# A change to a kernel

A Trainium2 kernel in raw Bass. Each change is traced through the code before it is run; then its result is given, and at the end why.

## The inputs

The reference program's inputs, by name, type and shape:

~~~text
x: float32 [6250, 256]
src: int32 [106250]
dst: int32 [106250]
L0_gnn_W_gcn: float32 [256, 64]
L0_gnn_b_gcn: float32 [64]
L0_gnn_W_out: float32 [64, 256]
L0_gnn_b_out: float32 [256]
L0_mix_w_qkv: float32 [256, 768]
L0_mix_b_qkv: float32 [768]
L0_mix_kln_g: float32 [32]
L0_mix_kln_b: float32 [32]
L0_mix_vln_g: float32 [32]
L0_mix_vln_b: float32 [32]
L0_mix_w1: float32 [256, 256]
L0_mix_b1: float32 [256]
L0_mix_w2: float32 [256, 256]
L0_mix_b2: float32 [256]
L0_ffn_Wr: float32 [256, 8]
L0_ffn_br: float32 [8]
L0_ffn_W1: float32 [8, 256, 256]
L0_ffn_b1: float32 [8, 256]
L0_ffn_g1: float32 [8, 256]
L0_ffn_be1: float32 [8, 256]
L0_ffn_m1: float32 [8, 256]
L0_ffn_v1: float32 [8, 256]
L0_ffn_W2: float32 [8, 256, 256]
L0_ffn_b2: float32 [8, 256]
L0_ffn_g2: float32 [8, 256]
L0_ffn_be2: float32 [8, 256]
L0_ffn_m2: float32 [8, 256]
L0_ffn_v2: float32 [8, 256]
L0_ffn_Wo: float32 [8, 256, 256]
L0_ffn_bo: float32 [8, 256]
L1_gnn_W: float32 [256, 256]
L1_gnn_att_src: float32 [8, 32]
L1_gnn_att_dst: float32 [8, 32]
L1_gnn_bias: float32 [256]
L1_mix_w_qkv: float32 [256, 1536]
L1_mix_w_out: float32 [512, 256]
L1_mix_b_out: float32 [256]
L1_ffn_W_gat: float32 [256, 16]
L1_ffn_att_src: float32 [4, 4]
L1_ffn_att_dst: float32 [4, 4]
L1_ffn_b_gat: float32 [16]
L1_ffn_ln_gamma: float32 [16]
L1_ffn_ln_beta: float32 [16]
L1_ffn_W1: float32 [4, 256, 512]
L1_ffn_b1: float32 [4, 512]
L1_ffn_W2: float32 [4, 512, 256]
L1_ffn_b2: float32 [4, 256]
L1_ffn_edge_index: int32 [2, 131072]
~~~

## The kernel

This version passes the check below. Parts that the changes do not touch are left out, as marked.

~~~python
import math
from contextlib import ExitStack
import concourse.bass as bass
from concourse import mybir
F32 = mybir.dt.float32
BF16 = mybir.dt.bfloat16
I32 = mybir.dt.int32
U32 = mybir.dt.uint32
ALU = mybir.AluOpType
ACT = mybir.ActivationFunctionType
AXX = mybir.AxisListType.X
ENG = mybir.EngineType
P = 128
N = 6250
D = 256
C = D // P
W = -(-N // P)
NP = W * P
TPI = 7
ITER = W // TPI
TOK = TPI * P
HALF = TOK // 2
assert W % TPI == 0 and HALF <= 512
HEADS = 8
# ... lines 25 to 31 left out
GROW = GH * GC + GH
E0, E1 = 8, 4
HID1 = 512
FH, FC = 4, 4
# ... lines 36 to 62 left out
    def sb(self, name, shape, dt=F32):
        return self.ctx.enter_context(self.nc.sbuf_tensor(f"{self.tag}_{name}", shape, dt, side=self.side))
    def ps(self, name, shape, dt=F32):
        return self.ctx.enter_context(self.nc.psum_tensor(f"{self.tag}_{name}", shape, dt))
    def sem(self, name):
        self.sems.append(self.nc.alloc_semaphore(f"{self.tag}_{name}"))
        return self.sems[-1]
class Steps:
    def __init__(self, eng, sem, start=0):
        self.eng, self.sem, self.n = eng, sem, start
# ... lines 73 to 104 left out
class Norm:
    def __init__(self, f, R, sets=1, small=False):
        self.R, self.sets = R, sets
        self.stats = f.sb("stats", [P, TPI, 6])
        self.mv = f.sb("mv", [P, TPI, 2])
        self.var = f.sb("var", [P, TPI])
        self.std = f.sb("std", [P, TPI])
        self.rstd = f.sb("rstd", [P, TPI])
        if not small:
            self.xn = f.sb("xn", [P, TPI, D])
            self.xt = f.sb("xt", [P, sets * TPI, C, P])
        self.pt = f.ps("pt", [P, 2, 512])
        self.s_stat, self.s_mv, self.s_var, self.s_std, self.s_rstd = (
            f.sem(n) for n in ("stat", "mv", "var", "std", "rstd"))
        self.s_seen = f.sem("seen")
        self.s_xn, self.s_tp, self.s_xt, self.s_xr = (f.sem(n) for n in ("xn", "tp", "xt", "xr"))
# ... lines 121 to 124 left out
    def tile_statistics(self, v, i, j):
        v.bn_stats(self.stats[:, j], xtile(self.R, TPI * i + j)).then_inc(self.s_stat, 1)
    def aggregate(self, v, i):
        v.wait_ge(self.s_stat, TPI * i + TPI)
        v.sem_inc(self.s_seen, 1)
        for j in range(TPI):
            v.bn_aggr(self.mv[:, j], self.stats[:, j]).then_inc(self.s_mv, 1)
        v.wait_ge(self.s_mv, TPI * i + TPI)
        v.tensor_scalar(self.var[:, :], self.mv[:, :, 1], LN_EPS, None, ALU.add).then_inc(self.s_var, 1)
    def normalise(self, v, i):
        R = self.R
        v.wait_ge(self.s_std, i + 1)
        v.reciprocal(self.rstd[:, :], self.std[:, :]).then_inc(self.s_rstd, 1)
        v.wait_ge(self.s_rstd, i + 1)
        v.wait_ge(self.s_tp, TPI * i)
        for j in range(TPI):
            v.tensor_scalar(self.xn[:, j], xtile(R, TPI * i + j), self.mv[:, j, 0:1], self.rstd[:, j:j + 1],
                            ALU.subtract, ALU.mult).then_inc(self.s_xn, 1)
# ... lines 143 to 147 left out
    def scalar_root(self, a, i):
        a.wait_ge(self.s_var, i + 1)
        a.activation(self.std[:, :], self.var[:, :], ACT.Sqrt).then_inc(self.s_std, 1)
    def place(self, i, j):
        return j if self.sets == 1 else TPI * (i % self.sets) + j
    def scalar_copy(self, a, i, j, keep=None):
        a.wait_ge(self.s_tp, TPI * i + j + 1)
        src = self.pt[:, j % 2, 0:C * P].rearrange("p (c t) -> p c t", c=C)
        if keep is None:
            a.activation(self.xt[:, self.place(i, j)], src, ACT.Copy).then_inc(self.s_xt, 1)
            a.sem_inc(self.s_xr, 1)
            return
        a.activation(self.xt[:, self.place(i, j)], src, ACT.Copy).then_inc(self.s_xt, 1)
        place = self.R.XT[:, :, :].rearrange("p c (w t) -> p c w t", t=P)[:, :, bass.ds(keep, 1), :]
        a.activation(place.rearrange("p c a t -> p c (a t)"), src, ACT.Copy).then_inc(self.s_xr, 1)
    def tensor(self, t, i, j):
        t.wait_ge(self.s_xn, TPI * i + j + 1)
# ... lines 165 to 167 left out
        mm.then_inc(self.s_tp, 1)
# ... lines 169 to 193 left out
class Prelude:
# ... lines 195 to 198 left out
    KV = 2 * HEADS * HC0
# ... lines 200 to 204 left out
    def store(cls, R, lo, n):
        return R.XT[:, :, :].rearrange("p c n -> p (c n)")[:, lo:lo + n]
# ... lines 207 to 209 left out
    def __init__(self, f, nc, R, A):
        self.nc, self.R, self.A = nc, R, A
        self.GROUPS = Stage1.first()
        self.wkv = self.weights(R)
        at = C * self.KV
# ... lines 215 to 230 left out
        self.std = f.sb("std", [P, 2, 2 * HEADS])
# ... lines 232 to 240 left out
        self.s_xt = [f.sem(f"xt{k}") for k in range(self.XTB)]
        self.s_c, self.s_kvp, self.s_kc, self.s_sq, self.s_red, self.s_var, self.s_std, self.s_k1, self.s_kv = (
            f.sem(n) for n in ("c", "kvp", "kc", "sq", "red", "var", "std", "k1", "kv"))
# ... lines 244 to 293 left out
        R = self.R
# ... lines 295 to 331 left out
    def scalar(self, a):
        R = self.R
        def taken(n):
# ... lines 335 to 341 left out
            a.activation(kc[:, self.HALFKV:self.KROW].rearrange("p (b e) -> p b e", e=self.VCOL)[:, :, 0:P],
                         src[:, self.HALFKV:self.KV].rearrange("p (b e) -> p b e", e=P), ACT.Copy).then_inc(self.s_kc, 1)
# ... lines 344 to 346 left out
        def root(n):
            a.wait_ge(self.s_var, n + 1)
            a.activation(self.std[:, n % 2], self.ssum[:, n % 2], ACT.Sqrt).then_inc(self.s_std, 1)
# ... lines 350 to 357 left out
    def vector(self, v):
        R = self.R
# ... lines 360 to 377 left out
        def variance(n):
            v.wait_ge(self.s_sq, n + 1)
            if n >= 2:
                v.wait_ge(self.s_std, n - 1)
# ... lines 382 to 385 left out
        def weigh(n):
            v.wait_ge(self.s_std, n + 1)
# ... lines 388 to 434 left out
class Front:
# ... lines 436 to 439 left out
    J = -(-GSLOTS // P)
    TILE_AT = HALVES - W
    COUNT_AT, KEYS_AT, RANKS_AT, PLACES_AT, SLOTS_AT, SPLIT_AT = 34, 36, 38, 40, 42, 50
    def __init__(self, f, nc, R, A):
        self.nc, self.R, self.A = nc, R, A
        J = self.J
        assert self.HALVES * self.BAT == GB and self.TILE_AT >= 1
        self.nm = Norm(f, R, self.SETS, small=True)
        self.wkv = Prelude.weights(R)
        at = C * Prelude.KV
        self.nm.xn = Prelude.store(R, at, TPI * D).rearrange("p (j d) -> p j d", j=TPI)
        at += TPI * D
        self.nm.xt = Prelude.store(R, at, self.SETS * TPI * C * P).rearrange("p (j c t) -> p j c t", j=self.SETS * TPI, c=C)
# ... lines 453 to 459 left out
        self.lo = f.sb("lo", [P, GB], BF16)
        self.hi = f.sb("hi", [P, GB], BF16)
# ... lines 462 to 469 left out
        self.std = f.sb("dstd", [P, W])
        self.wext = f.sb("wext", [P, C, GCN])
# ... lines 472 to 500 left out
        self.pext = f.ps("pext", [P, 2, 512])
# ... lines 502 to 509 left out
        self.s_w, self.s_kv, self.s_ep, self.s_ec, self.s_tab, self.s_xa = (
            f.sem(n) for n in ("w", "kv", "ep", "ec", "tab", "xa"))
        self.s_out = [f.sem(f"out{k}") for k in range(self.TABS)]
        self.s_xd = [f.sem(f"xd{j}") for j in range(self.SETS * TPI)]
# ... lines 514 to 526 left out
    def sync(self, s):
        A, R, nm = self.A, self.R, self.nm
        s.dma_start(self.di[:, :], A.gdst_t).then_inc(self.s_loaded, 16)
        s.dma_start(self.si[:, :], A.gsrc_t).then_inc(self.s_loaded, 16)
        for i in range(ITER):
            lo, hi = TPI * i, min(TPI * (i + 1), W - 1)
            s.dma_start(R.X[:, lo:hi, :], A.x[lo * P:hi * P, :].rearrange("(t p) d -> p t d", p=P)).then_inc(self.s_x[i], 16)
            if i == 1:
                s.dma_start(self.wext[:, :, :], rows(A.gcn_w)).then_inc(self.s_w, 16)
# ... lines 536 to 539 left out
        for n in range(W):
            i, j = divmod(n, TPI)
            s.wait_ge(nm.s_xt, n + 1)
            s.dma_start(R.xtd[n:n + 1, :, :].rearrange("a p d -> p (a d)"),
                        nm.xt[:, nm.place(i, j)].rearrange("p c t -> p (c t)")).then_inc(self.s_xd[nm.place(i, j)], 16)
# ... lines 545 to 551 left out
        for i in range(ITER):
            s.wait_ge(self.s_tab, i + 1)
            s.dma_start(R.tab0[i * TOK:(i + 1) * TOK, :].rearrange("(t p) d -> p t d", p=P), self.tabt[:, i % self.TABS])\
                .then_inc(self.s_out[i % self.TABS], 16)
        s.wait_ge(self.s_rout, 16)
        s.wait_ge(self.s_wout, 32)
        for k in range(self.TABS):
            s.wait_ge(self.s_out[k], 16 * ((ITER + self.TABS - 1 - k) // self.TABS))
        for k in range(self.SETS):
            for j in range(TPI):
                s.wait_ge(self.s_xd[nm.place(k, j)], 16 * ((ITER + self.SETS - 1 - k) // self.SETS))
    def pool(self, g):
        R, nm = self.R, self.nm
# ... lines 565 to 570 left out
    def tensor(self, t):
        R, nm = self.R, self.nm
# ... lines 573 to 578 left out
        def tile(n):
# ... lines 580 to 584 left out
            if n >= 2:
                t.wait_ge(self.s_ec, n - 1)
# ... lines 587 to 589 left out
            mm.then_inc(self.s_ep, 1)
# ... lines 591 to 618 left out
    def scalar(self, a):
        R, nm = self.R, self.nm
# ... lines 621 to 628 left out
        def taken(n):
            a.wait_ge(self.s_ep, n + 1)
            a.activation(self.xw[:, n, :], self.pext[:, n % 2, 0:GCN], ACT.Copy).then_inc(self.s_ec, 1)
        def normalise(i, j):
            if i >= ITER:
                return
            n = TPI * i + j
            a.wait_ge(nm.s_rstd, i + 1)
            if i:
                a.wait_ge(nm.s_tp, n - TPI + 1)
            a.activation(nm.xn[:, j], R.X[:, n, :], ACT.Identity, bias=R.less[:, n:n + 1],
                         scale=nm.rstd[:, j:j + 1]).then_inc(nm.s_xn, 1)
# ... lines 641 to 645 left out
        for n in range(W):
            i, j = divmod(n, TPI)
            if i >= self.SETS:
                a.wait_ge(self.s_ep, TPI * (i - self.SETS) + j + 1)
                a.wait_ge(self.s_xd[nm.place(i, j)], 16 * (i // self.SETS))
# ... lines 651 to 663 left out
        a.activation(self.std[:, :], self.std[:, :], ACT.Sqrt).then_inc(self.s_rooted, 1)
        def cast(i, k):
            if 0 <= i < ITER:
                x = self.xw[:, TPI * i:TPI * (i + 1), :]
                if k == 0:
                    a.wait_ge(self.s_scaled, i + 1)
                    if i >= self.TABS:
                        a.wait_ge(self.s_out[i % self.TABS], 16 * (i // self.TABS))
# ... lines 672 to 678 left out
    def vector(self, v):
        R, nm, J, last = self.R, self.nm, self.J, W - 1
# ... lines 681 to 695 left out
        def rates(i):
            v.wait_ge(nm.s_std, i + 1)
            v.wait_ge(nm.s_xn, TPI * i)
            st.then(v.reciprocal(nm.rstd[:, :], nm.std[:, :]))
            st.then(v.tensor_scalar(R.more[:, TPI * i:TPI * (i + 1)], nm.rstd[:, :], 1.0, None, ALU.add))
            v.scalar_tensor_tensor(R.less[:, TPI * i:TPI * (i + 1)], nm.mv[:, :, 0], -1.0, nm.rstd[:, :], ALU.mult, ALU.mult)\
                .then_inc(nm.s_rstd, 1)
# ... lines 703 to 794 left out
        def cut(i, k):
            if 0 <= i < ITER:
# ... lines 797 to 799 left out
                if k == 0:
                    v.tensor_tensor(x, x, part[0], ALU.subtract).then_inc(self.s_less, 1)
                else:
                    v.tensor_tensor(part[2], x, part[1], ALU.subtract).then_inc(self.s_tab, 1)
# ... lines 804 to 812 left out
        st.then(v.tensor_copy(self.lo[:, :], self.part[:, :]))
        st.then(v.tensor_scalar(self.part[:, :], self.si[:, :], 7, None, ALU.arith_shift_right))
        st.then(v.tensor_copy(self.hi[:, :], self.part[:, :]))
# ... lines 816 to 845 left out
        st.then(v.tensor_scalar(self.std[:, :], self.deg[:, 0:W], 1.0, None, ALU.max))
# ... lines 847 to 850 left out
        st.then(v.reciprocal(R.nsrc[:, :], self.std[:, :]))
        v.wait_ge(self.s_ec, W)
# ... lines 853 to 910 left out
def xtile(R, n):
    return R.X[:, bass.ds(n, 1), :].rearrange("p a d -> p (a d)")
class RouterSort:
    LOG, FREE = 17, 10
    SUB = [(k, b) for k in range(1, LOG + 1) for b in range(k - 1, -1, -1)]
    FIRST = FREE * (FREE + 1) // 2
    PIECE = 8
    UNIT1 = 1 + -(-FIRST // PIECE)
    COUNT0 = UNIT1 + 3 * (LOG - FREE)
    COUNTS = 8
    TOTAL = COUNT0 + (W - 1) // COUNTS
    KEEP = TOTAL + 2
    def __init__(self, f, nc, R, A):
        self.nc, self.R, self.A = nc, R, A
# ... lines 925 to 931 left out
        self.s_rec, self.s_part, self.s_step, self.s_piece, self.s_back, self.s_cnt, self.s_out = (
            f.sem(n) for n in ("srec", "spart", "sstep", "spiece", "sback", "scnt", "sout"))
    @classmethod
    def span(cls, u):
        if u < cls.UNIT1:
            lo = cls.PIECE * (u - 1)
            return max(lo, 0), max(min(lo + cls.PIECE, cls.FIRST), 0)
        k, part = divmod(u - cls.UNIT1, 3)
        lo = cls.FIRST + sum(cls.FREE + n for n in range(1, k + 1))
        if part == 0:
            return lo, lo + k + 1
        lo += k + 1 + (part - 1) * (cls.FREE // 2)
        return lo, lo + cls.FREE // 2
# ... lines 945 to 956 left out
    def sync_store(self, s):
        last = len(self.SUB)
        s.wait_ge(self.s_piece, self.COUNT0)
        s.dma_start(self.R.fkeys.rearrange("(p b) e -> p (b e)", p=P),
                    self.key[self.where(last, self.COUNT0)][:, :].bitcast(I32)).then_inc(self.s_out, 16)
        s.wait_ge(self.s_out, 16)
# ... lines 963 to 1015 left out
    def quarter(self, u, part, lo, hi):
        at, of = (max(part - 2, 0), 2) if self.turns(u) else (part, 4)
        if self.turns(u) and part < 2:
            return range(0)
        return range(lo + (hi - lo) * at // of, lo + (hi - lo) * (at + 1) // of)
    def vector(self, v, st, u, part):
# ... lines 1022 to 1031 left out
        elif self.COUNT0 <= u < self.TOTAL:
            lo = 1 + self.COUNTS * (u - self.COUNT0)
            for w in self.quarter(u, part, lo, lo + self.COUNTS):
# ... lines 1035 to 1045 left out
class Stage1:
# ... lines 1047 to 1061 left out
    def groups(cls, u):
        mark, at = cls.need(0), 0
        for n in range(1, ITER):
            end = E0 * (n - 1) + 6
            if u < end:
                lo = mark + (cls.need(n) - mark) * (u - at) // (end - at)
                return lo, mark + (cls.need(n) - mark) * (u + 1 - at) // (end - at)
# ... lines 1069 to 1071 left out
    def share(cls, u, k):
        lo, hi = cls.groups(u)
        return range(lo + (hi - lo) * k // 4, lo + (hi - lo) * (k + 1) // 4)
# ... lines 1075 to 1079 left out
    def uses(self):
# ... lines 1081 to 1083 left out
        out = coming(0, "mix", 4) + coming(0, "ht", 2) + coming(0, "y", PAIRS) + coming(0, "xt", PAIRS)
        out += coming(0, "lg", 1)
        for c in range(ITER):
            more = c + 1 < ITER
            for e in range(E0):
# ... lines 1089 to 1100 left out
                if e == 7 and more:
                    out += coming(c + 1, "xt", PAIRS) + coming(c + 1, "lg", 1)
        return out
    def __init__(self, f, nc, R, A):
        self.nc, self.R, self.A = nc, R, A
# ... lines 1106 to 1108 left out
        store = R.XT[:, :, :].rearrange("p c n -> p (c n)")
        size = E0 * C * D
        def weights(k):
            return store[:, k * size:(k + 1) * size].rearrange("p (e c d) -> p e c d", e=E0, c=C)
# ... lines 1113 to 1129 left out
        self.hid = f.sb("hid", [P, C, TOK])
# ... lines 1131 to 1134 left out
        self.mv = f.sb("mv", [P, TPI, 2])
        self.var = f.sb("var", [P, TPI])
        self.std = f.sb("std", [P, TPI])
        self.rstd = f.sb("rstd", [P, TPI])
        self.xn = f.sb("xn", [P, TPI, D])
        self.xt = f.sb("xt", [P, C, TOK])
# ... lines 1141 to 1144 left out
        self.h1 = f.sb("h1", [P, C, TOK])
        self.h2 = f.sb("h2", [P, C, TOK])
# ... lines 1147 to 1158 left out
        self.s_bs, self.s_mv, self.s_var, self.s_std, self.s_xn = (f.sem(n) for n in ("bs", "mv", "var", "std", "xn"))
# ... lines 1160 to 1163 left out
        self.at = {u: k for k, u in enumerate(self.uses())}
# ... lines 1165 to 1192 left out
        A, R = self.A, self.R
# ... lines 1194 to 1217 left out
    def tensor(self, t):
        R = self.R
# ... lines 1220 to 1263 left out
        def turn_rows(n, k):
            take("xt", n, k)
            t.wait_ge(self.s_xn, TPI * n + self.pair(k)[-1] + 1)
            for j in self.pair(k):
                for c in range(C):
                    o = (2 * (j - 2 * k) + c) * P
                    mm = t.transpose(self.side[:, o:o + P], self.xn[:, j, c * P:(c + 1) * P], R.ident[:, :])
            mm.then_inc(self.s_side, 1)
        def logits(n):
            take("lg", n, 0)
            t.wait_ge(self.s_sa, self.free[self.at["xt", n, self.PAIRS - 1]][1])
            for j in range(TPI):
                for c in range(C):
                    mm = t.matmul(self.side[:, j * E0:(j + 1) * E0], self.xt[:, c, j * P:(j + 1) * P], self.wr[:, c, :],
# ... lines 1278 to 1297 left out
        def layer(c, e, l, k):
# ... lines 1299 to 1307 left out
            if e == 0 and l == 0 and fb == 0:
                t.wait_ge(self.s_sa, self.free[self.at["xt", c, (1, self.PAIRS - 1)[h]]][1])
            src = self.h1 if l else self.xt
# ... lines 1311 to 1387 left out
    def scalar(self, a):
# ... lines 1389 to 1403 left out
        def spread_root(n):
            a.wait_ge(self.s_var, n + 1)
            a.activation(self.std[:, :], self.var[:, :], ACT.Sqrt).then_inc(self.s_std, 1)
        def rows_turned(n, k):
            arrived("xt", n, k)
            m = len(self.pair(k))
            a.activation(self.xt[:, :, 2 * k * P:(2 * k + m) * P].rearrange("p c (j t) -> p j c t", j=m),
# ... lines 1411 to 1481 left out
    def vector(self, v):
        R = self.R
# ... lines 1484 to 1524 left out
        def finish_sums(n):
            v.wait_ge(self.s_ndr, n + 1)
            h3 = self.hf[:, :, 0:GCN]
            st.then(v.reciprocal(self.nd[:, :], self.nd[:, :]))
# ... lines 1529 to 1542 left out
        def aggregate(n):
            v.wait_ge(self.s_bs, TPI * (n + 1))
            for j in range(TPI):
                v.bn_aggr(self.mv[:, j], self.stats[:, j]).then_inc(self.s_mv, 1)
            v.wait_ge(self.s_mv, TPI * (n + 1))
            v.tensor_scalar(self.var[:, :], self.mv[:, :, 1], LN_EPS, None, ALU.add).then_inc(self.s_var, 1)
        def deviation(n):
            v.wait_ge(self.s_std, n + 1)
            st.then(v.reciprocal(self.rstd[:, :], self.std[:, :]))
            if n:
                v.wait_ge(self.s_side, self.at["xt", n - 1, self.PAIRS - 1] + 1)
        def normalise(n, k):
            for j in self.pair(k):
                v.tensor_scalar(self.xn[:, j], x(n, j), self.mv[:, j, 0:1], self.rstd[:, j:j + 1], ALU.subtract,
                                ALU.mult).then_inc(self.s_xn, 1)
        wide = self.mx[:, :].unsqueeze(2).to_broadcast([P, TPI, E0])
        def take_logits(n):
# ... lines 1560 to 1564 left out
            st.then(v.tensor_tensor(self.lg[:, :, :], self.lg[:, :, :], wide, ALU.subtract))
            v.sem_inc(self.s_lg, 1)
        def weigh_gates(n):
            v.wait_ge(self.s_ex, n + 1)
            st.then(v.tensor_reduce(self.mx[:, :], self.lg[:, :, :], AXX, ALU.add))
            st.then(v.reciprocal(self.mx[:, :], self.mx[:, :]))
# ... lines 1571 to 1578 left out
            st.then(v.tensor_tensor(self.lg[:, :, :], self.gate[:, n % 2], self.gb[:, :, :], ALU.subtract))
            st.then(v.tensor_copy(self.gb[:, :, :], self.lg[:, :, :]))
            st.then(v.tensor_copy(g4[:, :, :, E0:2 * E0], every(self.gb[:, :, :])))
            st.then(v.tensor_tensor(self.lg[:, :, :], self.lg[:, :, :], self.gb[:, :, :], ALU.subtract))
# ... lines 1583 to 1611 left out
        st.then(v.reciprocal(scale[:, :, :], scale[:, :, :]))
        st.then(v.tensor_tensor(scale[:, :, :], scale[:, :, :], bn[:, :, 1, :], ALU.mult))
        st.then(v.tensor_tensor(shift[:, :, :], bn[:, :, 0, :], bn[:, :, 3, :], ALU.subtract))
# ... lines 1615 to 1620 left out
        for k in range(1, PARTS):
            st.then(v.tensor_tensor(self.bo[:, :], self.bo[:, :], self.bop[:, :], ALU.subtract))
# ... lines 1623 to 1631 left out
        for k in range(self.PAIRS):
            normalise(0, k)
        take_logits(0)
        for c in range(ITER):
            more = c + 1 < ITER
            for e in range(E0):
# ... lines 1638 to 1660 left out
                for k in range(self.PAIRS):
# ... lines 1662 to 1665 left out
                    if e == 7 and more:
                        normalise(c + 1, k)
# ... lines 1668 to 1675 left out
class RouterTables:
    J = -(-(-(-(FSLOTS + TURN) // P) * P) // P)
    def __init__(self, f, nc, R):
        self.nc, self.R = nc, R
        J = self.J
# ... lines 1681 to 1695 left out
        at = C * Stage2.KV + 2 * J * P
        self.cmp, self.mul = (Stage2.store(R, at + k * J * (W - 1), J * (W - 1)).rearrange("p (j w) -> p j w", j=J)
# ... lines 1698 to 1706 left out
        at = C * Stage2.KV
        self.srcf, self.dstf = (Stage2.store(R, at + k * J * P, J * P).rearrange("p (j e) -> p j e", e=P) for k in range(2))
# ... lines 1709 to 1714 left out
        (self.s_made, self.s_step, self.s_keyed, self.s_columns, self.s_moved, self.s_ordered, self.s_tabbed, self.s_cut,
         self.s_split, self.s_turned, self.s_put, self.s_out, self.s_short) = (f.sem(n) for n in (
# ... lines 1717 to 1726 left out
    def keys(self, v, st):
        R, row, last = self.R, self.row, W - 1
# ... lines 1729 to 1733 left out
        st.then(v.tensor_tensor(row[:, 1, 0:last], row[:, 0, 1:W], row[:, 0, 0:last], ALU.subtract))
# ... lines 1735 to 1747 left out
    def places(self, v, st):
        order, last, J = self.order, W - 1, self.J
# ... lines 1750 to 1754 left out
        st.then(v.tensor_tensor(order[:, 0, :], order[:, 0, :], self.ends[:, :], ALU.subtract))
        st.then(v.tensor_tensor(order[:, 0, :], order[:, 0, :], order[:, 1, :], ALU.add))
        st.then(v.tensor_tensor(self.gaps[:, 0, 1:W], order[:, 0, 1:W], order[:, 0, 0:last], ALU.subtract))
        st.then(v.tensor_tensor(self.gaps[:, 1, 1:W], order[:, 2, 1:W], order[:, 2, 0:last], ALU.subtract))
# ... lines 1759 to 1761 left out
        order, last, J = self.order, W - 1, self.J
# ... lines 1763 to 1775 left out
    def split(self, v, js):
        for j in js:
# ... lines 1778 to 1785 left out
            v.tensor_scalar(self.dstf[:, j], self.dsti[:, j % 2], self.off[:, j:j + 1], None, ALU.subtract)\
# ... lines 1787 to 1803 left out
            t.matmul(self.po[:, k * W:(k + 1) * W], self.col[0:W, k, :], self.move[0:W, :], start=True, stop=True)
        t.matmul(self.po[0:1, 3 * W:4 * W], self.rank[0:W, 0:1], self.R.ident[0:W, 0:W], start=True, stop=True)\
            .then_inc(self.s_ordered, 1)
    def turn(self, t, j):
        t.wait_ge(self.s_split, 2 * (j + 1))
        if j >= 2:
            t.wait_ge(self.s_put, 2 * (j - 1))
        t.transpose(self.pt[:, j % 2, 0:P], self.srcf[:, j], self.R.ident[:, :])
        t.transpose(self.pt[:, j % 2, P:2 * P], self.dstf[:, j], self.R.ident[:, :]).then_inc(self.s_turned, 1)
    def sync_slots(self, s):
        s.wait_ge(self.s_tabbed, 1)
        with self.nc.allow_non_contiguous_dma(reason="one number per slot, once"):
            s.dma_start(self.R.wdram[0:self.J * P].rearrange("(j p) -> p j", p=P), self.win_i[:, :]).then_inc(self.s_out, 16)
        s.dma_start(self.R.named, self.named[0:1, :, :].rearrange("a k w -> a (k w)")).then_inc(self.s_out, 16)
    def sync_edges(self, s):
        s.wait_ge(self.s_short, 1)
        s.dma_start(self.R.drowr.rearrange("(j p) e -> p j e", p=P), self.dstb[:, :, :]).then_inc(self.s_out, 16)
        s.wait_ge(self.s_put, 2 * self.J)
        s.dma_start(self.R.rsrcd, self.src_ix[:, :]).then_inc(self.s_out, 16)
        s.dma_start(self.R.rdreld, self.dst_rel[:, :]).then_inc(self.s_out, 16)
        s.wait_ge(self.s_out, 16 * 5)
def table1(nc, R, A):
# ... lines 1826 to 1832 stand in the diff
        gsum = f.sb("gsum", [P, C, 2 * HEADS])
        gmax = f.sb("gmax", [P, GH])
# ... lines 1835 to 1843 stand in the diff
                s.dma_start(wext[:, :, 0:GH * GC], rows(A.gat_w)).then_inc(s_w, 16)
                for k, row in enumerate((A.gat_src, A.gat_dst)):
                    s.dma_start(att[:, k, :], spread(row)).then_inc(s_w, 16)
                s.dma_start(wkv, rows(A.m1_kv)).then_inc(s_kv, 16)
                for i in range(ITER):
                    for j in range(TPI):
# ... lines 1850 to 1865 stand in the diff
                g.wait_ge(s_gm, 1)
                g.partition_all_reduce(R.gmaxa[:, :], gmax[:, :], P, bass.bass_isa.ReduceOp.max)
            @block.vector
            def _(v):
                st = Steps(v, s_st)
                nm.statistics(v, 0)
                nm.normalise(v, 0)
                v.wait_ge(s_w, 48)
                for c in range(C):
                    for k in range(2):
                        st.then(v.tensor_tensor(wa[:, :], wext[:, c, 0:GH * GC], att[:, k, :], ALU.mult))
                        o = GH * GC + k * GH
                        st.then(v.tensor_reduce(wext[:, c, o:o + GH], wa[:, :].rearrange("p (h c) -> p h c", h=GH),
                                                AXX, ALU.add))
# ... lines 1880 to 1889 stand in the diff
                        rt.places(v, qst)
                    if i == 2:
                        rt.slots(v, qst)
                    if i == 4:
                        rt.split(v, range(0, 5))
                    if i == 5:
                        rt.split(v, range(5, rt.J))
                    if i == 1:
                        v.wait_ge(s_kv, 16)
                    if 1 <= i < 1 + C:
                        w3 = wkv[:, i - 1, :].rearrange("p (g e) -> p g e", g=2 * HEADS)
                        st.then(v.tensor_reduce(gsum[:, i - 1, :], w3, AXX, ALU.add))
# ... lines 1902 to 1907 stand in the diff
                    .then_inc(s_gm, 1)
            @block.scalar
            def _(a):
                def taken(i, j):
                    n = TPI * i + j
                    a.wait_ge(s_ep, n + 1)
                    a.activation(R.gat[:, n, :], pext[:, n % 2, 0:GROW], ACT.Copy).then_inc(s_ec, 1)
                    a.activation(R.adl[:, n, 0:GH], pext[:, n % 2, GROW:EXT], ACT.Copy).then_inc(s_ec, 1)
# ... lines 1916 to 1924 stand in the diff
                        if j:
                            taken(i, j - 1)
                    taken(i, TPI - 1)
            @block.tensor
            def _(t):
                nm.tensor(t, 0, 0)
                for i in range(ITER):
                    for j in range(TPI):
                        n = TPI * i + j
                        if n + 1 < W:
                            t.wait_ge(nm.s_xt, n + 1 if j + 1 == TPI else n)
                            nm.tensor(t, *divmod(n + 1, TPI))
                        t.wait_ge(nm.s_xt, n + 1)
                        if n >= 2:
                            t.wait_ge(s_ec, 2 * (n - 1))
# ... lines 1940 to 1946 stand in the diff
                            rt.columns(t)
                        if (i, j) == (1, 3):
                            rt.ordered(t)
                        if (i, j) == (5, 5):
                            rt.turn(t, 0)
                            rt.turn(t, 1)
                        if i == 6:
                            rt.turn(t, j + 2)
                assert rt.J == TPI + 2
class Stage2:
    ROWS = 8
    HOTB = 4
    HOTT = 3
    BCB = 6
    HOTF = 4
    XTB = 2
    BANKS = 4
    GROUPS = GSLOTS // GROUP
    KV = 2 * HEADS * HC1
    HALFKV = KV // 2
    FEAT = GH * GC
    PAIRS = HALFKV // P
# ... lines 1969 to 1972 left out
    def store(cls, R, lo, n):
        return R.XT[:, :, :].rearrange("p c n -> p (c n)")[:, lo:lo + n]
    @classmethod
    def weights(cls, R):
        return cls.store(R, 0, C * cls.KV).rearrange("p (c n) -> p c n", c=C)
    def __init__(self, f, nc, R, A):
        self.nc, self.R, self.A = nc, R, A
        self.wkv = self.weights(R)
        at = C * self.KV
        self.rows = self.store(R, at, self.ROWS * GROUP * GROW).rearrange("p (b u d) -> p b u d", b=self.ROWS, u=GROUP)
        at += self.ROWS * GROUP * GROW
        self.kc = self.store(R, at, 2 * self.KV).rearrange("p (k n) -> p k n", k=2)
        at += 2 * self.KV
# ... lines 1986 to 1994 left out
        assert 2 * K * D <= C * self.KV and K * D + 2 * K * P <= 2 * self.KV
# ... lines 1996 to 2014 left out
        self.std = f.sb("std", [P, HEADS])
# ... lines 2016 to 2034 left out
        self.s_xt = [f.sem(f"xt{k}") for k in range(self.XTB)]
        self.s_kvp, self.s_kc, self.s_sq, self.s_var, self.s_std, self.s_k1, self.s_kv = (
            f.sem(n) for n in ("kvp", "kc", "sq", "var", "std", "k1", "kv"))
# ... lines 2038 to 2077 left out
    def pool(self, g):
        block_mask(g, Steps(g, self.s_mask), self.diag, HC1)
        for q in range(self.GROUPS):
# ... lines 2081 to 2083 left out
            for u in range(GROUP):
                t = GROUP * q + u
                g.indirect_dma_start(self.rows[:, b, u, :], None, self.R.tab1,
                                     bass.IndirectOffsetOnAxis(self.R.gsrc[:, t:t + 1], 0)).then_inc(self.s_rows[b], 16)
    def tensor(self, t):
        R = self.R
# ... lines 2090 to 2178 left out
    def scalar(self, a):
        R = self.R
# ... lines 2181 to 2221 left out
        def root(n):
            a.wait_ge(self.s_var, n + 1)
            a.activation(self.std[:, :], self.var[:, :], ACT.Sqrt).then_inc(self.s_std, 1)
# ... lines 2225 to 2229 left out
        a.activation(R.gat[:, :, self.FEAT:GROW], self.z0[:, :, :], ACT.Exp).then_inc(self.s_e0, 1)
# ... lines 2231 to 2242 left out
    def vector(self, v):
        R = self.R
# ... lines 2245 to 2279 left out
        def own_edges(q):
            lo, hi = GROUP * q, min(GROUP * q + GROUP, W)
            if lo >= hi:
                return
            _, ws = self.nc.values_load_multi_w_load_instructions(
                R.gperm[0:1, lo:hi], engines=(ENG.DVE,), min_val=0, max_val=W - 1,
                skip_runtime_bounds_check_because="a number of a window")
            for w in ws:
                a = R.gat[:, bass.ds(w, 1), 0:self.FEAT].rearrange("p a (h c) -> p (a h) c", h=GH)
                x = R.gat[:, bass.ds(w, 1), self.FEAT:GROW].rearrange("p a h -> p (a h)")
# ... lines 2290 to 2303 left out
        def weigh_values(n):
            v.wait_ge(self.s_std, n + 1)
            st.then(v.reciprocal(self.rs[:, :], self.std[:, :]))
# ... lines 2307 to 2309 left out
            u3 = self.kc[:, n % 2, self.HALFKV:self.KV].rearrange("p (h e) -> p h e", e=HC1)
# ... lines 2311 to 2346 left out
        st.then(v.tensor_tensor(z0, R.gat[:, :, self.FEAT:GROW], adst, ALU.add))
        st.then(v.tensor_tensor(adst, adst, lm, ALU.subtract))
        for k in range(PARTS):
            st.then(v.tensor_copy(self.adl[:, :, k, :], R.adl[:, :, :]))
            if k + 1 < PARTS:
                st.then(v.tensor_tensor(R.adl[:, :, :], R.adl[:, :, :], self.adl[:, :, k, :], ALU.subtract))
        v.sem_inc(self.s_lm, 1)
        st.then(v.scalar_tensor_tensor(z0, z0, 0.2, z0, ALU.mult, ALU.max))
        v.tensor_tensor(z0, z0, lm, ALU.subtract).then_inc(self.s_d0, 1)
# ... lines 2356 to 2361 left out
        for q in range(self.GROUPS):
            n, b = divmod(q, self.STEP)
            aws = placed(v, columns_of(R.gat, self.windows(ENG.DVE, q)))
# ... lines 2365 to 2377 left out
def router_table(nc, R, A):
    FX = FH * FC
    EXT = FX + 2 * FH
    with Phase(nc, "rtab") as f:
        nm = Norm(f, R, ITER, small=True)
        nm.xn = f.sb("xn", [P, TPI, D])
        nm.xt = R.gat[:, :, 0:D].rearrange("p w (c t) -> p w c t", c=C)
        s_xd = f.sem("xd")
        w = f.sb("w", [P, C, EXT])
        att = f.sb("att", [P, 2, FX])
        wa = f.sb("wa", [P, FX])
        den = R.gat[:, :, GH * GC:GROW]
# ... lines 2390 to 2397 left out
        with nc.Block() as block:
            @block.sync
            def _(s):
# ... lines 2401 to 2407 left out
                s.dma_start(R.rwin[0:1, :], R.wdram[0:RouterTables.J * P].unsqueeze(0)).then_inc(s_slots, 16)
# ... lines 2409 to 2412 left out
                for i in range(ITER):
# ... lines 2414 to 2416 left out
                    for j in range(TPI):
                        s.wait_ge(nm.s_xt, TPI * i + j + 1)
                        place = R.XT[:, :, :].rearrange("p c (w t) -> p c w t", t=P)[:, :, bass.ds(at[j], 1), :]
                        s.dma_start(place.rearrange("p c a t -> p c (a t)"), nm.xt[:, nm.place(i, j)])\
                            .then_inc(s_xd, 16)
                    s.wait_ge(s_e, 2 * i + 1)
                    s.dma_start(R.tabr[TOK * i:TOK * (i + 1), :].rearrange("(t p) d -> p t d", p=P),
# ... lines 2424 to 2427 left out
                s.wait_ge(s_xd, 16 * W)
            @block.vector
            def _(v):
                st = Steps(v, s_st)
                def scaled(i):
                    if i >= ITER:
                        return
                    a = R.gat[:, TPI * i:TPI * (i + 1), 0:GH * GC].rearrange("p t (h c) -> p t h c", c=GC)
# ... lines 2436 to 2440 left out
                def rates(i):
                    v.wait_ge(nm.s_std, i + 1)
                    v.wait_ge(nm.s_xn, TPI * i)
                    st.then(v.reciprocal(nm.rstd[:, :], nm.std[:, :]))
                    v.scalar_tensor_tensor(less[:, :], nm.mv[:, :, 0], -1.0, nm.rstd[:, :], ALU.mult, ALU.mult)\
                        .then_inc(nm.s_rstd, 1)
                st.then(v.tensor_scalar(den, den, 1e-30, None, ALU.max))
                st.then(v.reciprocal(den, den))
# ... lines 2449 to 2462 left out
                for i in range(ITER):
# ... lines 2464 to 2469 left out
                    p3 = pl[:, 0:TPI * EXT].rearrange("p (t e) -> p t e", e=EXT)
                    v.tensor_copy(R.racc[:, TPI * i:TPI * (i + 1), 0:FROW], p3[:, :, 0:FROW]).then_inc(s_e, 1)
                    v.tensor_copy(R.rdst[:, TPI * i:TPI * (i + 1), 0:FH], p3[:, :, FROW:EXT]).then_inc(s_e, 1)
                    if i == 0:
                        st.then(v.memset(R.racc[:, :, FROW:], 0.0))
                    if i == ITER - 3:
                        v.wait_ge(s_b, 16)
                        st.then(v.tensor_copy(b2p, bias[:, :, :]))
                        st.then(v.tensor_scalar(wa[0:PARTS, 0:1], R.ident[0:PARTS, 0:1], 1.0, None, ALU.subtract))
# ... lines 2479 to 2486 left out
            def _(g):
                for i in range(ITER):
                    g.wait_ge(s_m, i + 1)
                    x = R.X[:, TPI * i:TPI * (i + 1), :]
                    g.tensor_tensor(x, x, R.gat[:, TPI * i:TPI * (i + 1), 0:GH * GC], ALU.add).then_inc(s_p, 1)
# ... lines 2492 to 2494 left out
            def _(a):
                def normalise(i, j):
                    if i >= ITER:
                        return
                    n = TPI * i + j
                    a.wait_ge(nm.s_rstd, i + 1)
                    if i:
                        a.wait_ge(nm.s_tp, n - TPI + 1)
                    a.activation(nm.xn[:, j], R.X[:, n, :], ACT.Identity, bias=less[:, j:j + 1],
                                 scale=nm.rstd[:, j:j + 1]).then_inc(nm.s_xn, 1)
                nm.scalar_root(a, 0)
                for j in range(TPI):
                    normalise(0, j)
                nm.scalar_root(a, 1)
                for i in range(ITER):
                    for j in range(TPI):
                        nm.scalar_copy(a, i, j)
                        if j >= 2:
                            normalise(i + 1, j - 2)
                    for j in range(TPI - 2, TPI):
                        normalise(i + 1, j)
# ... lines 2516 to 2518 left out
            def _(t):
                nm.tensor(t, 0, 0)
                t.wait_ge(s_ready, 1)
                for i in range(ITER):
                    for j in range(TPI):
# ... lines 2524 to 2530 left out
                        for c in range(C):
                            mm = t.matmul(pl[:, j * EXT:(j + 1) * EXT], nm.xt[:, nm.place(i, j), c], w[:, c, :],
                                          start=(c == 0), stop=(c == C - 1))
                        mm.then_inc(s_l, 1)
class Stage3:
# ... lines 2536 to 2554 left out
    def __init__(self, f, nc, R, A, out):
        self.nc, self.R, self.A, self.out = nc, R, A, out
# ... lines 2557 to 2590 left out
        self.py = f.ps("py", [P, 2, 512])
# ... lines 2592 to 2600 left out
        self.s_h, self.s_g, self.s_y, self.s_take, self.s_x, self.s_out = (
            f.sem(n) for n in ("h", "g", "y", "take", "x", "out"))
        self.s_var, self.s_std, self.s_sc, self.s_soft = (f.sem(n) for n in ("var", "std", "sc", "soft"))
        self.plan()
    def plan(self):
# ... lines 2606 to 2625 left out
        self.batch, self.item, self.kept, self.place = {}, {}, [], {}
        self.freed, self.count_kept, self.final, moved = [], {}, [0] * len(self.units), 0
        self.final_at = [0] * len(self.units)
        for g in range(Q):
            for what, pair, k in self.steps[g]:
# ... lines 2631 to 2635 left out
                if g < self.ready[self.judge(u)] + 2:
                    used = [self.place[x] for x in self.kept if self.ready[self.judge(x[0])] + 1 + self.SHARES >= g]
                    slot = next(x for x in range(W) if x not in used)
                    self.kept.append((u, e, k))
                    self.place[u, e, k] = slot
# ... lines 2641 to 2690 left out
        R = self.R
# ... lines 2692 to 2752 left out
    def scalar(self, a):
        R = self.R
# ... lines 2755 to 2780 left out
        def root(u):
            n = self.judged[u][1]
            a.wait_ge(self.s_var, u + 1)
            a.activation(self.gr[:, 0:n], self.gr[:, 0:n], ACT.Sqrt).then_inc(self.s_std, 1)
# ... lines 2785 to 2816 left out
    def vector(self, v):
        R = self.R
        K, U, FX = self.K, self.UNIT, self.FEAT
# ... lines 2820 to 2848 left out
        def message(q):
# ... lines 2850 to 2860 left out
            st.then(v.tensor_tensor(rows, rows, part[:, :, 0, :], ALU.subtract))
            st.then(v.tensor_copy(part[:, :, 1, :], rows))
            v.tensor_tensor(part[:, :, 2, :], rows, part[:, :, 1, :], ALU.subtract).then_inc(self.s_part, 1)
# ... lines 2864 to 2872 left out
        def normal(u):
# ... lines 2874 to 2882 left out
            st.then(v.reciprocal(self.gz[:, 0:n], self.gz[:, 0:n]))
# ... lines 2884 to 2889 left out
            st.then(v.tensor_tensor(a, a, wide(m, n, FX), ALU.subtract))
# ... lines 2891 to 2893 left out
        def order(u):
# ... lines 2895 to 2897 left out
            v.wait_ge(self.s_std, u + 1)
            st.then(v.reciprocal(r, r))
# ... lines 2900 to 2913 left out
            v.tensor_tensor(s, s, wide(m, n, K), ALU.subtract).then_inc(self.s_sc, 1)
        def gates(u):
# ... lines 2916 to 2920 left out
            st.then(v.reciprocal(m, m))
            st.then(v.tensor_tensor(R.gate[:, r:r + n, :], s, wide(m, n, K), ALU.mult))
        def store(k):
            return R.XT[:, :, k * P:(k + 1) * P]
# ... lines 2925 to 2933 left out
        def take(pair, j, ws):
# ... lines 2935 to 2938 left out
            if (u, e, j) in self.place:
                if self.moved:
                    v.wait_ge(self.s_x, self.moved)
                v.tensor_copy(store(self.place[u, e, j]), y).then_inc(self.s_take, 1)
            else:
                update(u, e, j, y, ws[j])
        def stored(mine):
            for g in sorted({self.judge(x[0]) for x in mine}):
                r, n = self.judged[g]
                ws = self.ranked(ENG.DVE, r, n)
                part = [x for x in mine if self.judge(x[0]) == g]
                v.wait_ge(self.s_take, max(self.count_kept[x] for x in part))
                for u, e, j in part:
                    update(u, e, j, store(self.place[u, e, j]), ws[self.units[u][0] + j - r])
# ... lines 2953 to 2967 left out
        st.then(v.tensor_tensor(adst, adst, lm, ALU.subtract))
        for k in range(PARTS):
            st.then(v.tensor_copy(self.adr[:, :, k, :], R.rdst[:, :, :]))
            if k + 1 < PARTS:
                st.then(v.tensor_tensor(R.rdst[:, :, :], R.rdst[:, :, :], self.adr[:, :, k, :], ALU.subtract))
        v.sem_inc(self.s_lm, 1)
        st.then(v.scalar_tensor_tensor(z0, z0, 0.2, z0, ALU.mult, ALU.max))
        v.tensor_tensor(z0, z0, lm, ALU.subtract).then_inc(self.s_d0, 1)
# ... lines 2976 to 3018 left out
    def sync(self, s):
        A, R = self.A, self.R
# ... lines 3021 to 3034 left out
        def finished(u):
# ... lines 3036 to 3039 left out
            for j in range(full):
                s.dma_start(whole[:, bass.ds(ws[j], 1), :], R.X[:, bass.ds(ws[j], 1), :]).then_inc(self.s_out, 16)
            if full < n:
                s.dma_start(self.out[(W - 1) * P:N, :], R.X[0:N - (W - 1) * P, W - 1, :]).then_inc(self.s_out, 16)
# ... lines 3044 to 3051 left out
        s.wait_ge(self.s_out, 16 * W)
class Shared:
    pass
def build(nc, A, out):
    R = Shared()
    R.tab0 = nc.dram_tensor("tab0", [NP, GPAD], BF16).ap()
    R.tab1 = nc.dram_tensor("tab1", [NP, GROW], F32).ap()
    R.tabr = nc.dram_tensor("tabr", [NP, FROW], F32).ap()
    R.xtd = nc.dram_tensor("xtd", [W, P, C * P], F32).ap()
    R.fkeys = nc.dram_tensor("fkeys", [FB, P], I32).ap()
    R.drow = nc.dram_tensor("drow", [-(-(GSLOTS + TURN) // P) * P, P], BF16).ap()
    R.wdram = nc.dram_tensor("wdram", [16 * P], I32).ap()
    R.named = nc.dram_tensor("named", [1, 2 * W], I32).ap()
    R.rsrcd = nc.dram_tensor("rsrcd", [P, -(-(FSLOTS + TURN) // P) * P], U32).ap()
    R.rdreld = nc.dram_tensor("rdreld", [P, -(-(FSLOTS + TURN) // P) * P], BF16).ap()
    R.drowr = nc.dram_tensor("drowr", [-(-(FSLOTS + TURN) // P) * P, P], BF16).ap()
    GT, FT = -(-(GSLOTS + TURN) // P) * P, -(-(FSLOTS + TURN) // P) * P
    with Phase(nc, "all") as f, ExitStack() as late:
        R.ident = f.sb("ident", [P, P])
        R.identb = f.sb("identb", [P, P], BF16)
        R.iota = f.sb("iota", [P, P])
        R.ones = f.sb("ones", [P, P])
        R.mask = f.sb("mask", [P, W])
        R.X = f.sb("X", [P, W, D])
        R.XT = f.sb("XT", [P, C, NP])
        R.weff = f.sb("weff", [P, C, D])
        R.beff = f.sb("beff", [P, C])
        R.fstart = f.sb("fstart", [P, W])
        R.gmaxa = f.sb("gmaxa", [P, GH])
# ... lines 3081 to 3173 left out
~~~

## The check

Each version is built for the chip and then run in the instruction-level simulator with its race detector on. The run must end, and the outputs must be finite and agree with the reference within bounds. A version can fail by a data race, a semaphore race, a deadlock, NaN or inf, wrong values, a read of memory that it has not written, or a refusal by the build. The simulator fills memory that was never written with NaN and refuses most reads of bytes that still belong to an earlier tile.

## Change 1, to the kernel above

~~~diff
--- before.py
+++ after.py
@@ -1826,7 +1826,10 @@
     EXT = GROW + GH
     KV = 2 * HEADS * HC1
     with Phase(nc, "tab1") as f:
-        nm = Norm(f, R)
+        nm = Norm(f, R, sets=2, small=True)
+        nm.xn = f.sb("xn", [P, TPI, D])
+        at = C * Stage2.KV + 2 * RouterTables.J * (P + W - 1)
+        nm.xt = Stage2.store(R, at, 2 * TPI * D).rearrange("p (n c t) -> p n c t", c=C, t=P)
         wext = f.sb("wext", [P, C, EXT])
         att = f.sb("att", [P, 2, GH * GC])
         wa = f.sb("wa", [P, GH * GC])
@@ -1835,9 +1838,13 @@
         pext = f.ps("pext", [P, 2, 512])
         s_w, s_kv, s_st, s_ready, s_ep, s_ec, s_out, s_gm = (
             f.sem(n) for n in ("w", "kv", "st", "ready", "ep", "ec", "out", "gm"))
-        s_xd = [f.sem(f"xd{j}") for j in range(TPI)]
+        s_xd = [f.sem(f"xd{k}") for k in range(2 * TPI)]
         wkv = Stage2.weights(R)
         rt = RouterTables(f, nc, R)
+        CUT = W - 3
+        def stored(s, lo, hi):
+            s.wait_ge(s_ec, 2 * hi)
+            s.dma_start(R.tab1[lo * P:hi * P, :].rearrange("(t p) d -> p t d", p=P), R.gat[:, lo:hi, :]).then_inc(s_out, 16)
         with nc.Block() as block:
             @block.sync
             def _(s):
@@ -1850,16 +1857,20 @@
                         n = TPI * i + j
                         s.wait_ge(nm.s_xt, n + 1)
                         s.dma_start(R.xtd[n:n + 1, :, :].rearrange("a p d -> p (a d)"),
-                                    nm.xt[:, j].rearrange("p c t -> p (c t)")).then_inc(s_xd[j], 16)
-                    s.wait_ge(s_ec, 2 * TPI * (i + 1))
-                    s.dma_start(R.tab1[i * TOK:(i + 1) * TOK, :].rearrange("(t p) d -> p t d", p=P),
-                                R.gat[:, TPI * i:TPI * (i + 1), :]).then_inc(s_out, 16)
+                                    nm.xt[:, nm.place(i, j)].rearrange("p c t -> p (c t)"))\
+                            .then_inc(s_xd[nm.place(i, j)], 16)
+                        if n == W - 2:
+                            stored(s, TPI * i, CUT)
+                    if i + 1 < ITER:
+                        stored(s, TPI * i, TPI * (i + 1))
+                    else:
+                        stored(s, CUT, W)
                     if i == 4:
                         rt.sync_slots(s)
                 rt.sync_edges(s)
-                s.wait_ge(s_out, 16 * ITER)
-                for j in range(TPI):
-                    s.wait_ge(s_xd[j], 16 * ITER)
+                s.wait_ge(s_out, 16 * (ITER + 1))
+                for k in range(2 * TPI):
+                    s.wait_ge(s_xd[k], 16 * ((ITER + 1 - k // TPI) // 2))
             @block.gpsimd
             def _(g):
                 rt.pool(g)
@@ -1880,10 +1891,17 @@
                 v.sem_inc(s_ready, 1)
                 qst = Steps(v, rt.s_step)
                 rt.keys(v, qst)
+                def normalised(i):
+                    v.wait_ge(nm.s_std, i + 1)
+                    v.reciprocal(nm.rstd[:, :], nm.std[:, :]).then_inc(nm.s_rstd, 1)
+                    v.wait_ge(nm.s_rstd, i + 1)
+                    for j in range(TPI):
+                        v.wait_ge(nm.s_tp, TPI * (i - 1) + j + 1)
+                        v.tensor_scalar(nm.xn[:, j], xtile(R, TPI * i + j), nm.mv[:, j, 0:1], nm.rstd[:, j:j + 1],
+                                        ALU.subtract, ALU.mult).then_inc(nm.s_xn, 1)
                 for i in range(ITER):
                     if i + 1 < ITER:
                         nm.statistics(v, i + 1)
-                        nm.normalise(v, i + 1)
                     if i == 0:
                         rt.ranks(v, qst)
                     if i == 1:
@@ -1902,6 +1920,8 @@
                         st.then(v.tensor_scalar(gsum[:, i - 1, :], gsum[:, i - 1, :], 1.0 / HC1, None, ALU.mult))
                         st.then(v.tensor_tensor(w3, w3, gsum[:, i - 1, :].unsqueeze(2).to_broadcast([P, 2 * HEADS, HC1]),
                                                 ALU.subtract))
+                    if i + 1 < ITER:
+                        normalised(i + 1)
                 rt.put(v)
                 v.wait_ge(s_ec, 2 * W)
                 v.tensor_reduce(gmax[:, :], R.gat[:, :, GH * GC:GROW].rearrange("p t h -> p h t"), AXX, ALU.max)\
@@ -1916,9 +1936,9 @@
                 nm.scalar_root(a, 0)
                 for i in range(ITER):
                     for j in range(TPI):
-                        if i:
-                            a.wait_ge(s_ep, TPI * (i - 1) + j + 1)
-                            a.wait_ge(s_xd[j], 16 * i)
+                        if i >= 2:
+                            a.wait_ge(s_ep, TPI * (i - 2) + j + 1)
+                            a.wait_ge(s_xd[nm.place(i, j)], 16 * (i // 2))
                         nm.scalar_copy(a, i, j)
                         if j == TPI // 2 and i + 1 < ITER:
                             nm.scalar_root(a, i + 1)
@@ -1940,7 +1960,7 @@
                         if n == 0:
                             t.wait_ge(s_ready, 1)
                         for c in range(C):
-                            mm = t.matmul(pext[:, n % 2, 0:EXT], nm.xt[:, j, c], wext[:, c, :], start=(c == 0),
+                            mm = t.matmul(pext[:, n % 2, 0:EXT], nm.xt[:, nm.place(i, j), c], wext[:, c, :], start=(c == 0),
                                           stop=(c == C - 1))
                         mm.then_inc(s_ep, 1)
                         if (i, j) == (0, 3):
~~~

### Trace

1. Hunks in order.
   - Norm is now built with `sets=2, small=True`. `nm.xn` becomes a fresh SBUF buffer, and `nm.xt` becomes a view of `R.XT` with 14 places.
   - `s_xd` grows from 7 to 14 semaphores, and `CUT` and `stored` are new.
   - Sync stores `xtd` by place. The last `tab1` store is split, and the final counts change.
   - Vector gets `normalised`, moved from the head to the tail of the loop body, with a wait per tile.
   - Scalar waits from i = 2 on, by place.
   - The matmul reads `nm.xt[:, nm.place(i, j), c]`.

2. Constants: N = 6250 gives W = 49, so ITER = 7, and C = 2. `R.XT` holds C * NP = 12544 floats per partition. `assert rt.J == TPI + 2` gives J = 9.

3. Does the `nm.xt` view fit, and does it hit another view?
   - `at = C * KV + 2 * 9 * (128 + 48)` = C * KV + 3168.
   - RouterTables puts `cmp` and `mul` at C * KV + 2 * J * P, each J * (W - 1) = 432 floats, so they end at C * KV + 2304 + 864 = C * KV + 3168. The new view starts exactly there.
   - `srcf` and `dstf` take C * KV to C * KV + 2304, and `wkv` takes 0 to C * KV. Nothing printed overlaps the view.
   - It is 2 * 7 * 256 = 3584 long and ends at C * KV + 6752.
   - HC1 is not shown, but Stage2 lays `rows` (8 * GROUP * GROW) and 2 * KV after C * KV in the same store. `R.X` is added to `R.gat[..., 0:GH * GC]` at width 256, so GROW is above 256 and `rows` takes at least 2056. Then 4 * KV is at most 10488, C * KV at most 5244, and the end at most 11996. That is under 12544.
   - Lines 1681 to 1695, 1698 to 1706 and 1709 to 1714 are left out, and another view there cannot be ruled out.

4. Shapes. "p (n c t) -> p n c t" with c = 2 and t = 128 gives n = 14. `scalar_copy` writes `[P, C, P]` into place `7 * (i % 2) + j` from a `[P, C, P]` source. The matmul operand is `[P, 128]` in SBUF. The DMA flattens c and t, which are adjacent. With `small=True` the constructor makes no `xn`, so the name "xn" is not created twice. All operands are legal.

5. Reuse of a place in `nm.xt`. Readers are the matmul (`s_ep`) and the `xtd` DMA (`s_xd`).
   - i = 0 and 1: places 0 to 6 and 7 to 13, first use.
   - i = 2, j = 0 (n = 14): place 0, waits `s_ep` >= 1 and `s_xd[0]` >= 16. Matmul 0 and DMA 0 are exactly the earlier users.
   - i = 3, j = 4: place 11, `s_ep` >= 12 (n = 11) and 16 * 1, the DMA of i = 1.
   - i = 6, j = 6: place 6, `s_ep` >= 35 (n = 34) and 48, the DMAs of i = 0, 2 and 4.
   Each `s_xd` has one DMA in flight, since the next is issued only after a copy which waited for the previous one. The DMA page of the Trainium skill asks for one semaphore per slot in flight, and this is it. The `a.wait_ge(s_xd[...])` waits in this phase, with the `s_ep` waits beside them, therefore close the write-after-read.

6. Final counts. For k < 7, (7 + 1 - 0) // 2 = 4, for i = 0, 2, 4, 6. For k of 7 to 13, (8 - 1) // 2 = 3, for i = 1, 3, 5. The `tab1` stores are six whole ones plus 42:46 plus 46:49, so 8 = ITER + 1. `s_out` is waited only at the full total of 128, so sharing it between DMAs is harmless.

7. Are the split stores ordered after their data? At n = 47 sync runs `stored(s, 42, 46)` and waits `s_ec` >= 92. Scalar adds two per tile in order, so tile 45 is done. The later store waits 98, which is all 49 tiles. Can the 92 deadlock? Tile 45 is taken at (6, 4), whose copy needs `s_xd` only from i = 4, already issued by sync. It cannot.

8. `xn` reuse under the finer wait. `normalised(i)` writes `xn[:, j]` after `s_tp` >= 7 * (i - 1) + j + 1. For i = 1, j = 0 that is 1: the transpose of tile 0. For i = 6, j = 6 it is 42, tile 41. One `s_tp` increment follows each tile's last transpose, and matmuls complete in program order on TensorE. The line `v.wait_ge(nm.s_tp, ...)` settles it.

9. `rstd`, `mv`, `var`, `std` with the block moved.
   - `reciprocal` waits `s_std` i + 1, then `s_rstd` is waited before the scalar operand is read, which covers the stale [P,1] case that the VectorE page of the skill describes.
   - `mv` for i + 1 is written by `bn_aggr` only after seven `bn_stats` and a wait on `s_stat`. The tensor_scalars of group i come earlier on the same queue.
   - `var` of i + 1 is written after `normalised(i)` passed `s_std` >= i + 1, so the root of i has read it.
   - `std` of i + 1 is written after `s_var` i + 2, later on Vector than the waited reciprocal of i.
   The lines of `statistics` are partly left out.

10. Does moving `normalised(i + 1)` behind the router work create a cycle?
   - At loop i, before it runs, `s_xn` is 7 * (i + 1). TensorE can do transposes up to tile 7i + 6 and reaches (i, 5), stopping only at j = 6 when it asks for tile 7i + 7.
   - `columns` at (0, 3) and `ordered` at (1, 3) are inside that reach for i = 0 and i = 1, so `ranks` and `places` are not starved.
   - Scalar's `scalar_root(a, i + 1)` at j = 3 needs `s_var` i + 2 from `statistics(v, i + 1)`, which still leads the body.
   - Sync at i = 4 waits `s_tabbed`, after `stored` up to tile 34; Vector's `slots` ran at i = 2.
   - `turn(0)` and `turn(1)` at (5, 5) need `split` 0 and 1 from loop 4. At (5, 5) the transpose of tile 41 is issued first, so `s_tp` reaches 42 and `normalised(6)` ends. `turn(2)` at (6, 0) waits `s_put` >= 2; `rt.put(v)` comes right after loop 6, which holds no wait on it.
   The waits inside `ranks`, `slots` and `split` are left out; nothing printed names a later event.

11. `pt` banks: `j % 2`, with the unchanged `s_xt` waits. At j = 6 the next tile is j = 0, both bank 0, and `n + 1 if j + 1 == TPI else n` waits for that copy. `pext` is untouched.

12. Weights: `w3` work at i = 1 and 2 touches `wkv` only, after `s_kv` >= 16. It now precedes `normalised`, with no shared bytes. The new `nm.xt` bytes are all written by the copy before the matmul or DMA reads them, both after `s_xt` n + 1.

13. Weighing. No fault was found. The riskiest new access is Scalar's write into the two-set `nm.xt` inside `R.XT`, closed by `a.wait_ge(s_xd[nm.place(i, j)], 16 * (i // 2))`, the `s_ep` wait beside it, and the offset of step 3. The remaining doubt is the unseen RouterTables views and waits. The forecast is a pass.

Verdict before the run: it passes the check (chance of passing: 86 in 100).

### Result

The version passed the check. It also gave the right result on a Trainium2 chip.

## Why change 1 passed

A near version failed with a semaphore race:

~~~text
SemaphoreRace: Activation (I-29741) waits for semaphore $118 tab1_xd0 >= 16, which can be met by SP (I-29047) (incremented it to 16) and also by SP (I-29063) (incremented it to 32): on hardware the wait may pass after either.
~~~

From that version to this one:

~~~diff
--- before.py
+++ after.py
@@ -1839,5 +1839,5 @@
         s_w, s_kv, s_st, s_ready, s_ep, s_ec, s_out, s_gm = (
             f.sem(n) for n in ("w", "kv", "st", "ready", "ep", "ec", "out", "gm"))
-        s_xd = [f.sem(f"xd{j}") for j in range(TPI)]
+        s_xd = [f.sem(f"xd{k}") for k in range(2 * TPI)]
         wkv = Stage2.weights(R)
         rt = RouterTables(f, nc, R)
@@ -1858,5 +1858,6 @@
                         s.wait_ge(nm.s_xt, n + 1)
                         s.dma_start(R.xtd[n:n + 1, :, :].rearrange("a p d -> p (a d)"),
-                                    nm.xt[:, nm.place(i, j)].rearrange("p c t -> p (c t)")).then_inc(s_xd[j], 16)
+                                    nm.xt[:, nm.place(i, j)].rearrange("p c t -> p (c t)"))\
+                            .then_inc(s_xd[nm.place(i, j)], 16)
                         if n == W - 2:
                             stored(s, TPI * i, CUT)
@@ -1869,6 +1870,6 @@
                 rt.sync_edges(s)
                 s.wait_ge(s_out, 16 * (ITER + 1))
-                for j in range(TPI):
-                    s.wait_ge(s_xd[j], 16 * ITER)
+                for k in range(2 * TPI):
+                    s.wait_ge(s_xd[k], 16 * ((ITER + 1 - k // TPI) // 2))
             @block.gpsimd
             def _(g):
@@ -1938,5 +1939,5 @@
                         if i >= 2:
                             a.wait_ge(s_ep, TPI * (i - 2) + j + 1)
-                            a.wait_ge(s_xd[j], 16 * (i - 1))
+                            a.wait_ge(s_xd[nm.place(i, j)], 16 * (i // 2))
                         nm.scalar_copy(a, i, j)
                         if j == TPI // 2 and i + 1 < ITER:
~~~

The easiest place to break is the reuse of `nm.xt`. With `sets=2` a place is written again two trips later, so on trip 1 Scalar's copy takes places 7 to 13 without waiting for trip 0's `xtd` DMAs. DMAs of tiles n and n + 7 can then be in flight together.

The near version kept `s_xd[j]` for both sets and waited `16 * (i - 1)`. At i = 2, j = 0 that is `tab1_xd0 >= 16`. The message says SP's increment to 16 or the one to 32 can meet it; these are likely the DMAs of tiles 0 and 7. The DMA page of the Trainium skill gives the rule: two DMAs in flight on one semaphore can fill the count early, so each slot needs its own. The copy could then overwrite place 0 while tile 0 is still being read; that harm on a chip was not run.

In this version the DMA increments `s_xd[nm.place(i, j)]` and Scalar waits `16 * (i // 2)` on it. Semaphore 0 serves tiles 0, 14, 28 and 42 only. Tile 14's DMA follows tile 14's copy through `s.wait_ge(nm.s_xt, n + 1)`, and that copy waited for 16, so only tile 0 can meet the wait. `s_ep` covers the other reader, the matmul.

The trace in hindsight. Step 5 decided it: the trips at i = 2, 3 and 6 recount to `s_ep` 1, 12 and 35 and to `s_xd` 16, 16 and 48, and "one DMA in flight" per semaphore holds through the copy's wait. Step 6 recounts too: 4 and 3 DMAs per semaphore, and 8 stores. One clause is too narrow: step 12 says the `w3` work touches `wkv` only, but it also writes and reads `gsum`; that is a buffer of its own, so the step's conclusion stands.

Step 3 rested on left-out RouterTables views, step 9 on left-out lines of `statistics`, and step 10 on left-out waits in `ranks`, `slots` and `split`. The pass settles, for the simulator's check, that no such view collides and no such wait deadlocks; the right result on the chip is separate evidence for the runs made there.

To carry over. When a buffer filled or drained by DMA gains a second set, check that each place has its own semaphore and that the wait counts only that place's earlier DMAs, or that every increment which a wait does not count is ordered after the wait or after the increments it counts; without that order, a semaphore shared by both sets can be filled by the other set's DMA.
